# A change to a kernel

A Trainium2 kernel in Tile for eight cores. Each change is traced through the code before it is run; then its result is given, and at the end why.

## The inputs

From the reference program:

~~~python
kernel_name = 'mk_adaln_ffn_d1_seqx_r2_a36507'
~~~

The reference program's inputs, by name, type and shape, before any split over the cores:

~~~text
x: bfloat16 [4, 1024, 1024]
fside_BxSxS_0: bfloat16 [4, 1024, 1024]
cond_512: bfloat16 [4, 256]
L0_cond_w: bfloat16 [1024]
L0_cond_u: bfloat16 [1024]
L0_ffn_weight: bfloat16 [1024, 1024]
L0_ffn_bias: bfloat16 [1024]
~~~

## The kernel

This version passes the check below.

~~~python
from contextlib import ExitStack
from concourse import mybir, bass
from concourse.libnrt import PhysicalAddress, logical_to_physical_core_id, get_dma_mask_from_physical
from concourse.masks import make_identity
AF = mybir.ActivationFunctionType
OP = mybir.AluOpType
AX = mybir.AxisListType
ET = mybir.EngineType
BF = mybir.dt.bfloat16
F32 = mybir.dt.float32
CORES = ("core_a", "core_b", "hbm")
NB = 4
ORDER = """
c1 kca0 kcb0 eka0 cpe cw c2 ce cs ekb0 c3 cu wred wsg c7 wd
id0a0 ekva0 sd0a0 id0b0 ekvb0 sl2 wpe0 sd0b0 id10 wcp0 c4 sl0 wpe1 euk0 sd10 kc1
in00 kc2 wcp1 eukve0 c5 in10 c6 sn00 ent ek1 sn10 cde0 euk1 eukvo0 wbc ek2
ekm1 ekv2 euk2 cdo0 eukve1 ekv1 id01 lne0 eukvo2 id11 sd01 xb00 lno0 rqe0 cne0 xb10
sd11 rqo0 cno0 eukvo1 nme0 aek2 in01 nmo0 eukve2 in11 a2a0 sn01 tabS cde1 id02 sig0
cdo1 id12 g00 in02 sn11 sig1 g10 f0a0 sig2 sd02 f1a0 sig3 sd12 f0b0 tabE o00
f1b0 lne1 snd00 sn02 lno1 cne1 rqe1 nme1 cno1 xb02 rqo1 in12 nmo1 xb12 sl3 cde2
a2a1 sn12 cdo2 lne2 xb13 o10 lno2 g01 cne2 snd10 xb01 rqo2 cno2 kc3 rqe2 g11
nmo2 f0a1 ek3 nme2 xb03 a2a2 f0b1 ekv3 aek3 o01 xb11 f1a1 id03 euk3 id13 snd01
g12 f1b1 g02 in03 sd03 in13 o11 eukvo3 f0a2 snd11 sd13 f0b2 eukve3 sn03 cde3 o02
cdo3 lne3 snd02 f1xa2 sn13 rqe3 cne3 lno3 rqo3 cno3 nme3 f1xb2 nmo3 f1ya2 a2a3 o1x2
f1yb2 snd1x2 o1y2 snd1y2 g03 g13 wm f0xa3 f0xb3 f0ya3 o0x3 f0yb3 snd0x3 f1xa3 o0y3 f1xb3
snd0y3 f1ya3 o1x3 f1yb3 snd1x3 o1y3 snd1y3
""".split()
ENGINE = """
wred:S wsg:V sl2:S wcp0:V c4:G sl0:S wcp1:S eukve0:V eukvo0:G ekv2:V eukve1:G ekv1:V
eukvo2:V xb00:G xb10:G eukvo1:G eukve2:G id02:V id12:V g00:V g10:G xb02:G xb12:G sl3:S
xb13:G g01:V xb01:V g11:G xb03:G ekv3:V xb11:G id03:V id13:V g12:V g02:G eukvo3:G
eukve3:G g03:V g13:V
"""
EUK = 'dass'
INJ_DVE = '23'
K4 = True
XPE = ''
LATE = '123'
WARM = 8
PD = ''
Q2 = '1'
E30 = 10686474581524.463
def input_shard_spec():
    return {
        "x": (None, CORES, None),
        "fside_BxSxS_0": (None, None, CORES),
        "L0_cond_w": (CORES,),
        "L0_cond_u": (CORES,),
        "L0_ffn_weight": (CORES, None),
    }
def kernel(tc, ins, outs):
    nc = tc.nc
    V, S, G, T, SP = nc.vector, nc.scalar, nc.gpsimd, nc.tensor, nc.sync
    x, kv, cond = ins["x"], ins["fside_BxSxS_0"], ins["cond_512"]
    w, u = ins["L0_cond_w"], ins["L0_cond_u"]
    wt, bias = ins["L0_ffn_weight"], ins["L0_ffn_bias"]
    out = outs[0]
    groups = [list(range(8))]
    with (
        tc.sbuf_pool(name="const", bufs=1) as cp,
        tc.sbuf_pool(name="work", bufs=2) as wp,
        tc.psum_pool(name="ptr", bufs=2) as ptr,
        tc.psum_pool(name="pu", bufs=2) as pu,
        tc.psum_pool(name="pf", bufs=2) as pf,
        tc.psum_pool(name="po", bufs=2) as po,
    ):
        wall = cp.tile([128, 8, 1024], BF, name="wall")
        arecv = [cp.tile([128, 8, 128], BF, name=f"arecv{b}") for b in range(NB)]
        quarters = {"2": Q2, "3": "01"}
        names = [
            [f"{h}{q}" for h in "01" for q in ("xy" if h in quarters.get(str(b), "") else " ")] for b in range(NB)
        ]
        names = [[nm.strip() for nm in ns] for ns in names]
        pieces = [
            [(512 * int(nm[0]) + 256 * (nm[1:] == "y"), 256 if nm[1:] else 512) for nm in ns] for ns in names
        ]
        orecv = [
            [cp.tile([128, 7, n], BF, name=f"orecv{b}_{lo}") for lo, n in pieces[b]] for b in range(NB)
        ]
        vts = [cp.tile([128, 2, n], BF, name=f"vt{i}") for i, n in enumerate((512, 512, 1024))]
        vt = [vts[0][:, :, :], vts[1][:, :, :], vts[2][:, :, 0:512], vts[2][:, :, 512:1024]]
        xt = [cp.tile([128, 8, 128], BF, name=f"xt{b}") for b in range(NB)]
        xrow = [cp.tile([128, 1024], BF, name=f"xrow{b}") for b in range(NB)]
        wsb = wp.tile([128, 1024], BF, name="wsb", tag="at")
        condr = cp.tile([NB, 256], BF, name="condr")
        wu = cp.tile([128, 2], BF, name="wu")
        biasb = cp.tile([128, 1024], BF, name="biasb")
        def load_xrow(b):
            SP.dma_start(out=xrow[b][:], in_=x[b])
        with tc.manual_schedule(engines={ET.SP, ET.Activation}):
            SP.dma_start(out=condr[:], in_=cond[:, :])
            for i, (lo, n) in enumerate(((0, 1), (1, 1), (2, 2))):
                SP.dma_start_transpose(out=vts[i][:], in_=kv[lo : lo + n].rearrange("b (m e) c -> (b m) (e c)", e=2))
            for b in range(NB):
                if str(b) not in XPE:
                    SP.dma_start_transpose(out=xt[b][:], in_=x[b])
            S.preload_act_table_set("natural_log_exp_and_others")
            S.dma_start(out=wu[:, 0:1], in_=w[:].rearrange("(c o) -> c o", o=1))
            S.dma_start(out=wu[:, 1:2], in_=u[:].rearrange("(c o) -> c o", o=1))
            S.dma_start(out=wsb[:], in_=wt[:, :])
            for b in map(int, XPE):
                load_xrow(b)
            SP.dma_start(out=biasb[:], in_=bias[:].rearrange("(o f) -> o f", o=1).broadcast_to([128, 1024]))
            for b in range(NB):
                if str(b) not in XPE + LATE:
                    load_xrow(b)
        pid = SP.partition_id()
        ident = cp.tile([128, 128], BF, name="ident")
        make_identity(nc, ident[:])
        def small(name, n=NB, p=128):
            return cp.tile([p, n], F32, name=name)
        ones, sums, sdiag = small("ones", 128, NB), small("sums", 1, NB), small("sdiag", NB, NB)
        tf, dec, dec2, fac, lnfac, cap, lnf, lna = (small(n) for n in ("tf", "dec", "dec2", "fac", "lnfac", "cap", "lnf", "lna"))
        half1, slackb, uf, eu, kcap, ew, e1, tiny, thirty, lnhalf, asum, al2 = (
            small(n, 1) for n in ("half1", "slackb", "uf", "eu", "kcap", "ew", "e1", "tiny", "thirty", "lnhalf", "asum", "al2")
        )
        diag = [cp.tile([128, 128], BF, name=f"diag{b}") for b in range(NB)]
        power = [ident, diag[0]] + [cp.tile([128, 128], BF, name=f"power{i}") for i in (2, 3) if K4]
        dec4 = small("dec4")
        sgn = wp.tile([128, 1024], BF, name="sgn", tag="euk")
        wdiag = cp.tile([128, 128], BF, name="wdiag")
        wmine = cp.tile([128, 1024], BF, name="wmine")
        dummy = cp.tile([128, 256], BF, name="dummy")
        xb = [[cp.tile([128, 512], F32, name=f"xb{b}{h}") for h in range(2)] for b in range(NB)]
        aek = {}
        for b in map(int, INJ_DVE):
            aek[b] = [cp.tile([128, 513], BF, name=f"aek{b}{e}") for e in range(2)]
            G.memset(aek[b][0][:, 512:513], 0.0)
            G.memset(aek[b][1][:, 0:1], 0.0)
        engine = {n: {"S": S, "V": V, "G": G}[e] for n, e in (p.split(":") for p in ENGINE.split())}
        st = [dict(v=vt[b]) for b in range(NB)]
        g = {}
        ops = {}
        with (
            tc.manual_schedule(engines={ET.Activation, ET.PE, ET.DVE, ET.Pool, ET.SP}),
            ExitStack() as stack,
        ):
            def ent():
                cc = g["cc"] = stack.enter_context(
                    tc.collective(
                        replica_groups=groups,
                        shared_outs=[wall[:]] + [t[:] for t in arecv] + [t[:] for ts in orecv for t in ts],
                        sems=1 + NB + sum(len(p) for p in pieces) + 3,
                    )
                )
                g["sw"], g["sa"], g["so"], g["loc"] = cc.sems[0], cc.sems[1 : 1 + NB], cc.sems[1 + NB : -3], cc.sems[-3:]
            sent = []
            def warm(n, pool=po, **kw):
                ps = pool.tile([128, 512], F32, **kw) if kw else pool.tile([128, 512], F32, name="pout")
                for _ in range(n):
                    T.matmul(ps[:, 0:256], dummy[:, 0:128], dummy[:], start=True, stop=True)
            def c1():
                V.tensor_reduce(sums[:], condr[:], AX.X, OP.add)
                V.tensor_scalar(sdiag[:], ident[0:NB, 0:NB], sums[:, 0:1], None, OP.mult)
            def cpe():
                g["pc"] = pu.tile([128, NB], F32, name="pc", tag="u")
                T.matmul(g["pc"][:], ones[:], sdiag[:], start=True, stop=True)
            def cw():
                S.activation(ew[:], wu[:, 0:1], AF.Exp)
                S.activation(e1[:], ew[:], AF.Exp, scale=-1.0, bias=lnhalf[:, 0:1])
            def c2():
                V.tensor_scalar(tf[:], g["pc"][:], -1.0, 80.0, OP.mult, OP.min)
            def ce():
                S.activation(tf[:], tf[:], AF.Exp)
            def c3():
                V.tensor_scalar(tf[:], tf[:], 1.0, None, OP.add)
                V.reciprocal(tf[:], tf[:])
                V.tensor_scalar(dec[:], tf[:], 1.0, e1[:, 0:1], OP.add, OP.mult)
                V.tensor_scalar(diag[0][:], ident[:], dec[:, 0:1], None, OP.mult)
                V.tensor_tensor(dec2[:], dec[:], dec[:], OP.mult)
                if K4:
                    V.tensor_scalar(power[2][:], ident[:], dec2[:, 0:1], None, OP.mult)
                    V.tensor_scalar(power[3][:], ident[:], dec2[:, 0:1], dec[:, 0:1], OP.mult, OP.mult)
                    V.tensor_tensor(dec4[:], dec2[:], dec2[:], OP.mult)
            def cs():
                V.tensor_copy(uf[:], wu[:, 1:2])
                V.tensor_scalar(slackb[:], uf[:], -1.0, 30.0, OP.mult, OP.add)
                V.tensor_scalar(kcap[:], slackb[:], 30.0, 88.0, OP.max, OP.min)
            def cu():
                S.activation(eu[:], uf[:], AF.Exp)
            def c4():
                eng = engine["c4"]
                eng.tensor_scalar(fac[:], tf[:], 0.2, 0.8, OP.mult, OP.add)
                eng.tensor_scalar(cap[:], fac[:], 1e8, None, OP.mult)
                for b in range(1, NB):
                    eng.tensor_scalar(diag[b][:], ident[:], dec[:, b : b + 1], None, OP.mult)
            def c7():
                S.activation(lnf[:], tf[:], AF.Ln, scale=0.5, bias=half1[:, 0:1])
            def c6():
                V.tensor_scalar(lna[:], lnf[:], ew[:, 0:1], None, OP.subtract)
            def c5():
                S.activation(lnfac[:], fac[:], AF.Ln)
            def wred():
                if engine["wred"] is S:
                    S.activation(wmine[:], wsb[:], AF.Abs, accum_out=asum[:, 0:1])
                else:
                    V.tensor_reduce(asum[:], wsb[:], AX.X, OP.add, apply_absolute_value=True)
            def wsg():
                engine["wsg"].tensor_scalar(sgn[:], wsb[:], 0.0, 0.5, OP.is_ge, OP.subtract)
            def wd():
                V.tensor_scalar(al2[:], asum[:], 2.0 / 1024.0, None, OP.mult)
                V.tensor_scalar(wdiag[:], ident[:], al2[:, 0:1], None, OP.mult)
            def wpe(h):
                g[h] = po.tile([128, 512], F32, name="pout")
                for i in range(4):
                    cb = h * 4 + i
                    T.matmul(g[h][:, i * 128 : (i + 1) * 128], sgn[:, cb * 128 : (cb + 1) * 128], wdiag[:], start=True, stop=True)
            def wcp(h):
                cols = slice(h * 512, (h + 1) * 512)
                if engine[f"wcp{h}"] is S:
                    S.activation(wmine[:, cols], g[h][:], AF.Copy)
                else:
                    V.tensor_copy(wmine[:, cols], g[h][:])
            def wbc():
                cc = g["cc"]
                inc = cc.remote_dma_broadcast_einops(wall[:], wmine[:], remote_sem=g["sw"], repeat="R p f -> S p R f")
                cc.wait_inc(g["sw"], inc, acquire=[wall[:]])
            def sig_t(b):
                pt = st[b]["sigt"] = ptr.tile([128, 8, 128], BF, name="pt")
                for j in range(8):
                    T.transpose(pt[:, j, :], xrow[b][:, j * 128 : (j + 1) * 128], ident[:])
            def sigmoid(b):
                S.activation(xt[b][:], st[b]["sigt"][:] if str(b) in XPE else xt[b][:], AF.Sigmoid)
            def kc0(h):
                kc = st[0][f"kc{h}"] = cp.tile([128, 2, 256], BF, name=f"kc0{h}")
                V.tensor_scalar(kc[:], vt[0][:, :, 256 * h : 256 * h + 256], 30.0, None, OP.min)
            def ek0(h):
                ek = st[0][f"ek{h}"] = cp.tile([128, 2, 256], BF, name=f"ek0{h}")
                S.activation(ek[:], st[0][f"kc{h}"][:], AF.Exp)
            def ekv0(h):
                if h == 0:
                    st[0]["ekv"] = wp.tile([128, 2, 512], BF, name="ekv", bufs=3)
                cols = slice(256 * h, 256 * h + 256)
                V.tensor_tensor(st[0]["ekv"][:, :, cols], st[0][f"ek{h}"][:], st[0]["v"][:, :, cols], OP.mult)
            def id00(h):
                ea, eb = st[0]["ek0"], st[0].get("ek1")
                up = st[0][f"ud0{h}"] = pu.tile([128, 512], F32, name="up", tag="u")
                cur = ea if h == 0 else eb
                T.matmul(up[:, 0:256], ident[:], cur[:, 0, :], start=True, stop=False)
                if h == 1:
                    T.matmul(up[:, 0:1], diag[0][:], ea[:, 1, 255:256], start=False, stop=False)
                T.matmul(up[:, 1:256], diag[0][:], cur[:, 1, 0:255], start=False, stop=True)
            def sd00(h):
                a2 = dec2[:, 0:1].broadcast_to([128, 256])
                if h == 0:
                    st[0]["rd0"] = wp.tile([128, 512], BF, name="rd0")
                res = st[0]["rd0"]
                cols = slice(256 * h, 256 * h + 256)
                V.tensor_tensor_scan(
                    res[:, cols], a2, st[0][f"ud0{h}"][:, 0:256], 0.0 if h == 0 else res[:, 255:256], OP.mult, OP.add
                )
            def id10():
                ea, eb = st[0]["ek0"], st[0]["ek1"]
                up = st[0]["ud1"] = pu.tile([128, 512], F32, name="up", tag="u")
                T.matmul(up[:, 0:256], ident[:], ea[:, 1, :], start=True, stop=False)
                T.matmul(up[:, 256:512], ident[:], eb[:, 1, :], start=False, stop=False)
                T.matmul(up[:, 0:255], diag[0][:], ea[:, 0, 1:256], start=False, stop=False)
                T.matmul(up[:, 255:511], diag[0][:], eb[:, 0, :], start=False, stop=True)
            def by4(t):
                return [t[:, r % 2, r // 2 :: 2] for r in range(4)]
            def mac(out_ap, i, src, start=False, stop=False):
                T.matmul(out_ap, power[i][:], src, start=start, stop=stop)
            def k4_id00(h):
                xs = by4(st[0][f"ek{h}"])
                up = st[0][f"ud0{h}"] = pu.tile([128, 512], F32, name="up", tag="u")
                mac(up[:, 0:128], 0, xs[0], start=True)
                if h == 1:
                    before = by4(st[0]["ek0"])
                    for i in (1, 2, 3):
                        mac(up[:, 0:1], i, before[4 - i][:, 127:128])
                for i in (1, 2, 3):
                    mac(up[:, 1:128], i, xs[4 - i][:, 0:127], stop=i == 3)
            def k4_sd00(h):
                if h == 0:
                    st[0]["rd0"] = wp.tile([128, 512], BF, name="rd0")
                res = st[0]["rd0"]
                V.tensor_tensor_scan(
                    res[:, 128 * h : 128 * h + 128],
                    dec4[:, 0:1].broadcast_to([128, 128]),
                    st[0][f"ud0{h}"][:, 0:128],
                    0.0 if h == 0 else res[:, 127:128],
                    OP.mult,
                    OP.add,
                )
            def k4_id10():
                xa, xc = by4(st[0]["ek0"]), by4(st[0]["ek1"])
                up = st[0]["ud1"] = pu.tile([128, 512], F32, name="up", tag="u")
                mac(up[:, 0:128], 0, xa[3], start=True)
                mac(up[:, 128:256], 0, xc[3])
                for i in (1, 2, 3):
                    mac(up[:, 0:127], i, xa[i - 1][:, 1:128])
                    mac(up[:, 127:255], i, xc[i - 1], stop=i == 3)
            def k4_inject(back):
                xs = by4(st[0]["ekv"])
                up = st[0][f"un{back}"] = pu.tile([128, 512], F32, name="up", tag="u")
                mac(up[:, 0:256], 0, xs[3 if back else 0], start=True)
                for i in (1, 2, 3):
                    if back:
                        mac(up[:, 0:255], i, xs[i - 1][:, 1:256], stop=i == 3)
                    else:
                        mac(up[:, 1:256], i, xs[4 - i][:, 0:255], stop=i == 3)
            def k4_scan(nm, back):
                res = st[0][f"r{nm}{back}"] = wp.tile([128, 512], BF, name=f"r{nm}{back}")
                step = -1 if back else 1
                V.tensor_tensor_scan(
                    res[:, 0:256][:, ::step],
                    dec4[:, 0:1].broadcast_to([128, 256]),
                    st[0][f"u{nm}{back}"][:, 0:256][:, ::step],
                    0.0,
                    OP.mult,
                    OP.add,
                )
            def k4_combine(nm, e):
                ctr = st[0]["euk"][:, e, :] if nm == "d" else st[0][f"eukv{e}"][:]
                ps = st[0][f"c{nm}{e}"] = pf.tile([128, 512], F32, name="ps", tag="f")
                mac(ps[:], 0, ctr, start=True)
                for r in (e, e + 2):
                    o = ps[:, r // 2 :: 2]
                    for i in (1, 2):
                        if nm == "n":
                            mac(o, abs(r - i), by4(st[0]["ekv"])[i])
                        else:
                            mac(o[:, 0:128], abs(r - i), by4(st[0]["ek0"])[i])
                            mac(o[:, 128:256], abs(r - i), by4(st[0]["ek1"])[i])
                    mac(o, r, st[0][f"r{nm}0"][:, 0:256])
                    mac(o, 3 - r, st[0][f"r{nm}1"][:, 0:256], stop=r == e + 2)
            def front_kc(b):
                st[b]["kc"] = wp.tile([128, 2, 512], BF, name="kc")
                V.tensor_scalar(st[b]["kc"][:], st[b]["v"][:], kcap[:, 0:1] if EUK[b] == "a" else 30.0, None, OP.min)
            def front_ek(b):
                st[b]["ek"] = st[b]["E"] = wp.tile([128, 2, 512], BF, name="E")
                S.activation(st[b]["ek"][:], st[b]["kc"][:], AF.Exp)
            def front_ekm(b):
                st[b]["ek"] = wp.tile([128, 2, 512], BF, name="ekm", bufs=1)
                V.tensor_scalar(st[b]["ek"][:], st[b]["E"][:], E30, None, OP.min)
            def front_aek(b):
                S.activation(aek[b][0][:, 0:512], st[b]["kc"][:, 0, :], AF.Exp, bias=lna[:, b : b + 1])
                S.activation(aek[b][1][:, 1:513], st[b]["kc"][:, 1, :], AF.Exp, bias=lna[:, b : b + 1])
            def front_ekv(b):
                st[b]["ekv"] = wp.tile([128, 2, 512], BF, name="ekv", bufs=3)
                engine[f"ekv{b}"].tensor_tensor(st[b]["ekv"][:], st[b]["ek"][:], st[b]["v"][:], OP.mult)
            def front_sl(b):
                st[b]["sl"] = wp.tile([128, 2, 512], F32, name="slack", bufs=2)
                if engine[f"sl{b}"] is V:
                    V.tensor_scalar(st[b]["sl"][:], st[b]["v"][:], uf[:, 0:1], 30.0, OP.add, OP.min)
                else:
                    S.activation(st[b]["sl"][:], st[b]["v"][:], AF.Relu, scale=-1.0, bias=slackb[:, 0:1])
            def front_euk(b):
                st[b]["euk"] = wp.tile([128, 2, 512], BF, name="euk", tag="euk")
                if EUK[b] == "a":
                    V.tensor_scalar(st[b]["euk"][:], st[b]["E"][:], eu[:, 0:1], E30, OP.mult, OP.min)
                elif engine[f"sl{b}"] is V:
                    S.activation(st[b]["euk"][:], st[b]["sl"][:], AF.Exp)
                else:
                    S.activation(st[b]["euk"][:], st[b]["sl"][:], AF.Exp, scale=-1.0, bias=thirty[:, 0:1])
            def front_eukv(b, e):
                st[b][f"eukv{e}"] = wp.tile([128, 512], BF, name=f"eukv{e}")
                engine[f"eukv{'eo'[e]}{b}"].tensor_tensor(st[b][f"eukv{e}"][:], st[b]["euk"][:, e, :], st[b]["v"][:, e, :], OP.mult)
            SRC = {"d": "ek", "n": "ekv"}
            def inject(b, nm, back):
                if b == 0 and (nm == "d" or K4):
                    return (k4_id10() if K4 else id10()) if nm == "d" else k4_inject(back)
                d, src = diag[b][:], st[b][SRC[nm]]
                if nm == "d" and b in aek:
                    up = st[b][f"u{nm}{back}"] = wp.tile([128, 512], BF, name=f"ub{back}")
                    eng = engine[f"id{back}{b}"]
                    if back:
                        eng.tensor_tensor(up[:], src[:, 1, :], aek[b][0][:, 1:513], OP.add)
                    else:
                        eng.tensor_tensor(up[:], src[:, 0, :], aek[b][1][:, 0:512], OP.add)
                    return
                up = pu.tile([128, 512], F32, name="up", tag="u")
                if not back:
                    T.matmul(up[:], ident[:], src[:, 0, :], start=True, stop=False)
                    T.matmul(up[:, 1:512], d, src[:, 1, 0:511], start=False, stop=True)
                else:
                    T.matmul(up[:], ident[:], src[:, 1, :], start=True, stop=False)
                    T.matmul(up[:, 0:511], d, src[:, 0, 1:512], start=False, stop=True)
                st[b][f"u{nm}{back}"] = up
            def scan(b, nm, back):
                if b == 0 and K4:
                    return k4_scan(nm, back)
                a2 = dec2[:, b : b + 1].broadcast_to([128, 512])
                up = st[b][f"u{nm}{back}"]
                res = wp.tile([128, 512], BF, name=f"r{nm}{back}")
                if not back:
                    V.tensor_tensor_scan(res[:], a2, up[:], 0.0, OP.mult, OP.add)
                else:
                    V.tensor_tensor_scan(res[:, ::-1], a2, up[:, ::-1], 0.0, OP.mult, OP.add)
                st[b][f"r{nm}{back}"] = res
            def combine(b, nm, e):
                if b == 0 and K4:
                    return k4_combine(nm, e)
                d = diag[b][:]
                ctr = st[b]["euk"][:, e, :] if nm == "d" else st[b][f"eukv{e}"][:]
                fe, bo = st[b][f"r{nm}0"], st[b][f"r{nm}1"]
                onto = nm == "d" and str(b) in PD
                if onto:
                    ps = st[b][f"pd{e}"]
                else:
                    ps = pf.tile([128, 512], F32, name="ps", tag="f")
                    T.matmul(ps[:], ident[:], ctr, start=True, stop=False)
                T.matmul(ps[:], d if e else ident[:], fe[:], start=False, stop=False, skip_group_check=onto)
                T.matmul(ps[:], ident[:] if e else d, bo[:], start=False, stop=True, skip_group_check=onto)
                st[b][f"c{nm}{e}"] = ps
            def centre(b, e):
                ps = st[b][f"pd{e}"] = pf.tile([128, 512], F32, name="ps", tag="f")
                src = st[b]["sl"][:, e, :]
                if engine[f"sl{b}"] is V:
                    S.activation(ps[:], src, AF.Exp)
                else:
                    S.activation(ps[:], src, AF.Exp, scale=-1.0, bias=thirty[:, 0:1])
            def ln(b, e):
                st[b][f"ln{e}"] = wp.tile([128, 512], F32, name=f"ln{e}", bufs=1)
                S.activation(st[b][f"ln{e}"][:], st[b][f"cd{e}"][:], AF.Ln, bias=tiny[:, 0:1])
            def rq(b, e):
                st[b][f"rq{e}"] = wp.tile([128, 512], BF, name=f"rq{e}")
                S.activation(st[b][f"rq{e}"][:], st[b][f"ln{e}"][:], AF.Exp, scale=-1.0, bias=lnfac[:, b : b + 1])
            def num(b, e):
                if "at" not in st[b]:
                    st[b]["at"] = wp.tile([128, 8, 128], BF, name="at", tag="at")
                atv = st[b]["at"][:].rearrange("c s q -> c (s q)").rearrange("c (m e) -> c e m", e=2)
                V.scalar_tensor_tensor(atv[:, e, :], st[b][f"rq{e}"][:], cap[:, b : b + 1], st[b][f"cn{e}"][:], OP.min, OP.mult)
            def a2a(b):
                cc, sa = g["cc"], g["sa"]
                inc = cc.remote_dma_broadcast_einops(arecv[b][:], st[b]["at"][:], remote_sem=sa[b], rearrange="R p S q -> S p R q")
                cc.wait_inc(sa[b], inc, acquire=[arecv[b][:]])
                if b == 0:
                    for c in map(int, LATE):
                        G.memset(xrow[c][0:1, 0:1], 0.0)
                        load_xrow(c)
            def xbias(b, h):
                cols = slice(h * 512, (h + 1) * 512)
                engine[f"xb{h}{b}"].tensor_tensor(xb[b][h][:], xrow[b][:, cols], biasb[:, cols], OP.add)
            def gate(b, h):
                st[b][f"am{h}"] = wp.tile([128, 4, 128], BF, name=f"am{h}")
                blk = slice(4 * h, 4 * h + 4)
                engine[f"g{h}{b}"].tensor_tensor(st[b][f"am{h}"][:], arecv[b][:, blk, :], xt[b][:, blk, :], OP.mult)
            def ffn(b, i, part):
                lo, n = pieces[b][i]
                if part == 0:
                    st[b][f"po{i}"] = po.tile([128, 512], F32, name="pout")
                for r in range(4 * part, 4 * part + 4):
                    T.matmul(
                        st[b][f"po{i}"][:, 0:n],
                        st[b][f"am{part}"][:, r % 4, :],
                        wall[:, lo // 128 : (lo + n) // 128, r * 128 : (r + 1) * 128],
                        start=r == 0,
                        stop=r == 7,
                    )
            def ffn_out(b, i):
                lo, n = pieces[b][i]
                h, c = lo // 512, lo % 512
                ob = st[b][f"ob{i}"] = cp.tile([128, n], BF, name=f"ob{b}_{i}")
                V.tensor_tensor(ob[:], st[b][f"po{i}"][:, 0:n], xb[b][h][:, c : c + n], OP.add)
            def send(b, i):
                lo, n = pieces[b][i]
                cc, so, loc = g["cc"], g["so"], g["loc"]
                k = len(sent)
                sem, ob, dst_t = so[sum(len(p) for p in pieces[:b]) + i], st[b][f"ob{i}"], orecv[b][i]
                for arm in tc.SwitchCoreId([ET.Pool], n=128):
                    rank = arm.logical % 8
                    base = arm.logical - rank
                    node = arm.node_id_4
                    if rank == 0:
                        inc = 0
                        for r in range(1, 8):
                            src = logical_to_physical_core_id(base + r, node)
                            inc += bin(get_dma_mask_from_physical(src, arm.pa.phys)).count("1")
                        cc.wait_entry_barrier(synchronizes=[])
                        cc.wait_inc(sem, inc, acquire=[dst_t[:]])
                    else:
                        dst = PhysicalAddress.from_phys(logical_to_physical_core_id(base, node), node_id=node)
                        mask = get_dma_mask_from_physical(arm.pa.phys, dst.phys)
                        if k >= 3:
                            settle(k - 3, mask)
                        cc.remote_dma(
                            dst_t[:, rank - 1, :],
                            ob[:],
                            remote_sem=sem,
                            pid=dst.pnc,
                            routing_id=dst.rid,
                            dma_engine_mask=mask,
                            local_sem=loc[k % 3],
                        )
                sent.append(ob)
                ov = out[b].rearrange("(r q) o -> q r o", q=128)[:, :, lo : lo + n]
                with tc.If(pid == 0):
                    SP.dma_start(out=ov[:, 0, :], in_=ob[:])
                    SP.dma_start(out=ov[:, 1:8, :], in_=dst_t[:])
            def settle(k, mask):
                g["cc"].wait_inc(g["loc"][k % 3], bin(mask).count("1"), block_collective=True)
            def settle_all():
                for arm in tc.SwitchCoreId([ET.Pool], n=128):
                    rank = arm.logical % 8
                    if rank:
                        dst = PhysicalAddress.from_phys(
                            logical_to_physical_core_id(arm.logical - rank, arm.node_id_4), node_id=arm.node_id_4
                        )
                        mask = get_dma_mask_from_physical(arm.pa.phys, dst.phys)
                        for k in range(len(sent) - 3, len(sent)):
                            settle(k, mask)
            for f in (c1, cpe, cw, c2, ce, c3, cs, cu, c4, c5, c6, c7, wred, wsg, wd, wbc, ent):
                ops[f.__name__] = f
            ops["wm"] = lambda: warm(WARM, pu, name="up", tag="u")
            ops["tabS"] = lambda: S.preload_act_table_set("sigmoid_and_others")
            ops["tabE"] = lambda: S.preload_act_table_set("natural_log_exp_and_others")
            def add(name, f, *args):
                ops[name] = lambda: f(*args)
            for h in range(2):
                add(f"wpe{h}", wpe, h)
                add(f"wcp{h}", wcp, h)
                for nm, f in (("kc", kc0), ("ek", ek0), ("ekv", ekv0), ("id0", k4_id00 if K4 else id00), ("sd0", k4_sd00 if K4 else sd00)):
                    add(f"{nm}{'ab'[h]}0", f, h)
            for b in range(NB):
                for nm, f in (
                    ("kc", front_kc), ("ek", front_ek), ("ekv", front_ekv),
                    ("ekm", front_ekm), ("aek", front_aek), ("sl", front_sl), ("euk", front_euk), ("X", sig_t), ("sig", sigmoid), ("a2a", a2a),
                ):
                    add(f"{nm}{b}", f, b)
                for h in range(2):
                    e = "eo"[h]
                    for nm in "dn":
                        add(f"i{nm}{h}{b}", inject, b, nm, h)
                        add(f"s{nm}{h}{b}", scan, b, nm, h)
                        add(f"c{nm}{e}{b}", combine, b, nm, h)
                    for nm, f in (("eukv", front_eukv), ("ln", ln), ("rq", rq), ("nm", num)):
                        add(f"{nm}{e}{b}", f, b, h)
                    for nm, f in (("g", gate), ("xb", xbias)):
                        add(f"{nm}{h}{b}", f, b, h)
                    add(f"pd{e}{b}", centre, b, h)
                for i, nm in enumerate(names[b]):
                    add(f"o{nm}{b}", ffn_out, b, i)
                    add(f"snd{nm}{b}", send, b, i)
                    add(f"f{nm}a{b}", ffn, b, i, 0)
                    add(f"f{nm}b{b}", ffn, b, i, 1)
            V.memset(dummy[:], 0.0)
            V.memset(lnhalf[:], -0.6931471805599453)
            V.memset(tiny[:], 1e-19)
            V.memset(half1[:], 0.5)
            V.memset(thirty[:], 30.0)
            V.memset(ones[:], 1.0)
            warm(14)
            for name in ORDER:
                ops[name]()
            settle_all()
~~~

## The check

Each version is built for the chip and then run in the instruction-level simulator with its race detector on. The run must end, and the outputs must be finite and agree with the reference within bounds. A version can fail by a data race, a semaphore race, a deadlock, NaN or inf, wrong values, a read of memory that it has not written, or a refusal by the build. The simulator fills memory that was never written with NaN and refuses most reads of bytes that still belong to an earlier tile. Tile gives a tile its slot at its first write; tiles of one tag take their slots in the order in which the code first writes them, while other ready work may be reordered; a deadlock over slots is found when the kernel is built. The race detector takes semaphore waits and drains, with what follows from them, as order. Queue order serves between TensorE's matmuls and transposes, except in the row-tile case below; on another engine it does not order a compute instruction's write after an earlier compute instruction's read, whatever the distance. It also counts as data races, when nothing orders them, two engines on one PSUM bank and 32-partition quadrant, reads included; two matmuls from different row tiles of one tiling mode into one bank and quadrant; and two Pool instructions in which different Q7 cores both read or both write the same 16 partitions, the cores being counted from each operand's start partition. A wait on an engine's compute instruction covers its earlier compute instructions. Most reads of SBUF or PSUM bytes last written under another tensor's name are refused, padding included.

## Change 1, to the kernel above

~~~diff
--- before.py
+++ after.py
@@ -11,32 +11,32 @@
 CORES = ("core_a", "core_b", "hbm")
 NB = 4
 ORDER = """
-c1 kca0 kcb0 eka0 cpe cw c2 ce cs ekb0 c3 cu wred wsg c7 wd
-id0a0 ekva0 sd0a0 id0b0 ekvb0 sl2 wpe0 sd0b0 id10 wcp0 c4 sl0 wpe1 euk0 sd10 kc1
-in00 kc2 wcp1 eukve0 c5 in10 c6 sn00 ent ek1 sn10 cde0 euk1 eukvo0 wbc ek2
-ekm1 ekv2 euk2 cdo0 eukve1 ekv1 id01 lne0 eukvo2 id11 sd01 xb00 lno0 rqe0 cne0 xb10
-sd11 rqo0 cno0 eukvo1 nme0 aek2 in01 nmo0 eukve2 in11 a2a0 sn01 tabS cde1 id02 sig0
-cdo1 id12 g00 in02 sn11 sig1 g10 f0a0 sig2 sd02 f1a0 sig3 sd12 f0b0 tabE o00
-f1b0 lne1 snd00 sn02 lno1 cne1 rqe1 nme1 cno1 xb02 rqo1 in12 nmo1 xb12 sl3 cde2
-a2a1 sn12 cdo2 lne2 xb13 o10 lno2 g01 cne2 snd10 xb01 rqo2 cno2 kc3 rqe2 g11
-nmo2 f0a1 ek3 nme2 xb03 a2a2 f0b1 ekv3 aek3 o01 xb11 f1a1 id03 euk3 id13 snd01
-g12 f1b1 g02 in03 sd03 in13 o11 eukvo3 f0a2 snd11 sd13 f0b2 eukve3 sn03 cde3 o02
-cdo3 lne3 snd02 f1xa2 sn13 rqe3 cne3 lno3 rqo3 cno3 nme3 f1xb2 nmo3 f1ya2 a2a3 o1x2
-f1yb2 snd1x2 o1y2 snd1y2 g03 g13 wm f0xa3 f0xb3 f0ya3 o0x3 f0yb3 snd0x3 f1xa3 o0y3 f1xb3
-snd0y3 f1ya3 o1x3 f1yb3 snd1x3 o1y3 snd1y3
+c1 kca0 cpe cw c2 kcb0 ce cs eka0 ekb0 c3 sl0 c7 kc1 cu id0a0
+ekva0 ekvb0 sd0a0 id0b0 sd0b0 wred wd kc2 c4 id10 kc3 euk0 c5 wsg in00 c6
+wpe1 ek1 sd10 eukvo0 wpe0 sn00 ek2 ekm1 cde0 eukve0 wcp1 ek3 wcp0 ent in10 lne0
+ekv3 id01 aek2 euk1 wbc eukvo1 sn10 cdo0 rqe0 sd01 id11 lno0 xb10 ekv1 rqo0 cne0
+xb00 eukve1 tabS in01 nme0 sig0 cno0 sd11 ekv2 sig2 nmo0 in11 a2a0 id02 cde1 sig1
+id12 sn01 cdo1 sig3 in02 g00 tabE g10 sn11 f0a0 lne1 f0b0 rqe1 sd02 lno1 cne1
+o00 rqo1 cno1 snd00 nme1 f1a0 sl2 nmo1 xb11 a2a1 sd12 f1b0 euk2 xb01 eukve2 in12
+aek3 o10 g11 snd10 cde2 g01 lne2 cdo2 sn02 id03 rqe2 f0a1 sn12 lno2 id13 rqo2
+f0b1 sd03 cne2 eukvo2 sl3 o01 cno2 snd01 nme2 euk3 f1a1 nmo2 eukve3 sd13 f1b1 a2a2
+o11 in03 xb13 cde3 eukvo3 snd11 g02 in13 g12 lne3 sn03 xb02 f0a2 rqe3 f0b2 sn13
+xb12 cdo3 o02 cne3 xb03 snd02 lno3 cno3 rqo3 nme3 f1xa2 nmo3 f1xb2 a2a3 f1ya2 o1x2
+f1yb2 snd1x2 g03 o1y2 wm f0xa3 g13 snd1y2 f0ya3 f0xb3 f0yb3 o0x3 o0y3 snd0x3 f1xa3 snd0y3
+f1ya3 f1xb3 f1yb3 o1x3 o1y3 snd1x3 snd1y3
 """.split()
 ENGINE = """
-wred:S wsg:V sl2:S wcp0:V c4:G sl0:S wcp1:S eukve0:V eukvo0:G ekv2:V eukve1:G ekv1:V
-eukvo2:V xb00:G xb10:G eukvo1:G eukve2:G id02:V id12:V g00:V g10:G xb02:G xb12:G sl3:S
-xb13:G g01:V xb01:V g11:G xb03:G ekv3:V xb11:G id03:V id13:V g12:V g02:G eukvo3:G
-eukve3:G g03:V g13:V
+sl0:S wred:S c4:G wsg:V eukvo0:G eukve0:G wcp1:V wcp0:V ekv3:V eukvo1:V xb10:G ekv1:V
+xb00:G eukve1:V ekv2:G id02:V id12:G g00:V g10:G sl2:S xb11:G xb01:G eukve2:V g11:V
+g01:V id03:G id13:G eukvo2:G sl3:S eukve3:G xb13:G eukvo3:V g02:V g12:V xb02:G xb12:G
+xb03:V g03:V g13:G
 """
 EUK = 'dass'
 INJ_DVE = '23'
 K4 = True
 XPE = ''
 LATE = '123'
-WARM = 8
+WARM = 3
 PD = ''
 Q2 = '1'
 E30 = 10686474581524.463
~~~

### Trace

Step 1. The diff, hunk by hunk.
- ORDER is rewritten as a whole. The functions are unchanged. What moves is the program order of each engine's queue, and so the places of the first writes of rotating tags, among them `kc`, `E`, `ekv`, `euk`, `slack`, `at`, `ub*` in `wp` (bufs=2, `ekv` 3), `u` in `pu`, `f` in `pf`, `pout` in `po` (2 each).
- ENGINE is rewritten. `ekv3` stays on V, `ekv2` moves from V to G, `wcp0` and `wcp1` are on V, `eukve0` moves to G, `id02` is V, `id12`, `id03` and `id13` are G, and `sl0`, `sl2` and `sl3` stay on S.
- WARM goes from 8 to 3: the `wm` filler matmuls into `pu` tag `u`. No shape changes.

Step 2. Definitions before uses in the first two ORDER lines. `sl0` reads `slackb`, written by `cs` earlier. `c7` reads `tf` after `c3`. `id0a0` uses `power[2]` and `power[3]` from `c3`. `c5` reads `fac` after `c4` (G). `wsg` precedes `wpe1`, and `wd` follows `wred`. `c6` reads `lnf` from `c7` and precedes `aek2`. `wpe1` before `wpe0` is only a swap of two `pout` tiles, each copied by its own `wcp`. Each read has an earlier writer.

Step 3. PSUM tag `u`, two slots: `pc`, `id0a0`, `id0b0` (after `c2`), `id10` (after `sd0a0`), `in00` (after `sd0b0`), `in10` (after `sd10` and `sn00`), `id01` (after `sn00`), `id11` (after `sd01`), `in01` with only `id11` live, `in11` after `sd11`. Later, `in02` comes after `sn01` and `in12` after `sn11`; `in03` and `in13` come after `sn02` and `sn12`; `wm` follows `sn13`. Never more than two tiles are live in program order.

Step 4. PSUM tags `f` and `pout`. `cne0` follows `lne0` and `lno0`; `cde1` and `cdo1` follow `nme0` and `nmo0`. `cne3` precedes `lno3`, but `lne3` has already freed `cde3`'s bank, so two are live. For `pout`, `f0xa3` and `f0ya3` follow `o1x2` and `o1y2`; the interleaved groups lie in different banks, so a `start=r == 0` in one clears no bits of the other. Nothing sticks there.

Step 5. Engine legality of the moved ops. `id12`, `id03` and `id13` on G take the `b in aek` branch: SBUF inputs `src`, `aek`, and an SBUF output `wp.tile(... name=f"ub{back}")`. `eukve0`, `ekv2`, `xb*` and `g*` on G also touch only SBUF. `wcp` reads PSUM, and it is on V. The Trainium skill's PSUM page bars only GpSimd from PSUM, so no operand is illegal.

Step 6. Tag `kc`, two slots: `kc1`, `kc2`, `kc3`. `kc3` (V, second line) comes before `ek1`, the only reader of the `kc1` tile. Question: can S reach `ek1` while V stands at `kc3`? After `wred`, S has `euk0` (reads `slack` and `thirty`, and takes a first `euk` slot), then `c5` (reads `fac`, written by G in `c4` from `tf`), then `ek1`. None needs a V result issued after `kc3`. S runs `ek1`, the slot is freed and V goes on: a stall, with no cycle.

Step 7. Tag `euk`, two slots: `euk0`, `sgn`, `euk1`. `euk1` (V) comes before `cdo0`, which still reads `euk0`. The other slot holds `sgn`, whose readers `wpe1` and `wpe0` are earlier on PE, so a slot becomes free without `cdo0`.

Step 8. Tag `E`, from `wp.tile([128, 2, 512], BF, name="E")` with no `bufs`, hence the pool's `bufs=2`. Only `front_ek` writes it, for b = 1, 2, 3; batch 0 uses `cp` tiles. The relevant ORDER is:
`wpe1 ek1 sd10 eukvo0 wpe0 sn00 ek2 ekm1 cde0 eukve0 wcp1 ek3 wcp0 ent in10 lne0 / ekv3 id01 aek2 euk1 ...`
First trip: `ek1` takes slot 0. Second: `ek2` takes slot 1. Third: `ek3` needs slot 0 or slot 1 back.

Step 9. Who holds slot 0? For b = 1, `EUK[1]` is `a`, so `front_euk` runs `V.tensor_scalar(st[b]["euk"][:], st[b]["E"][:], eu[:, 0:1], E30, ...)`. E of batch 1 is therefore read by `ekm1` and again by `euk1`, both on V. `ekm1` precedes `ek3`; `euk1` follows it. Slot 0 is free only after `euk1`.

Step 10. Who holds slot 1? `EUK[2]` is `s`, with no `ekm2` in ORDER, so `st[2]["ek"]` is the E tile itself. Its readers are `ekv2` (G), `id02` (V: `src[:, 0, :]`) and `id12` (G: `src[:, 1, :]`). `ekv2` and `id02` are in the next ORDER line and `id12` after that. `id02` is behind `euk1` on V, so slot 1 is free later than slot 0.

Step 11. V's queue from `ek3` on: `wcp1`, `wcp0`, then `ekv3`, then `euk1`. ENGINE gives `ekv3:V`, and `front_ekv` reads `st[b]["ek"][:]`. For b = 3 that is the E tile written by `ek3`, since no `ekm3` exists. So `ekv3` cannot start before `ek3` has written.

Step 12. Question: is there a cycle, or can V pass `ekv3`? The block is `tc.manual_schedule(engines={ET.Activation, ET.PE, ET.DVE, ET.Pool, ET.SP})`, which names both S and V, and the engine queues are in order. S: `ek3` waits for a slot of `E`, earliest after `euk1`. V: `euk1` is queued behind `ekv3`. V: `ekv3` waits for `ek3`. The cycle closes as `ek3` → `euk1` → `ekv3` → `ek3`. Neither other engine breaks it: G's `ekv2` alone does not free slot 1, since `id02` is on V behind the same `ekv3`. In the earlier order `ek3` stood after `euk1`, `ekv2`, `id02` and `id12`, so the chain was absent.

Step 13. Remaining places. `ekv` has three slots, and four tiles in the order `ekv0`, `ekv3`, `ekv1`, `ekv2`; `ekv2` needs `ekv0` gone, whose last reader `cno0` is earlier. `slack`: `sl0`, `sl2`, `sl3` rotate after `euk0`. `at`: `at1` takes the slot of `wsb`, read by `wred` and `wsg` before it. WARM only shortens the filler. No second fault appears here.

Step 14. Weighing. The cycle over tag `E` does not depend on timing: two slots, three tiles, and the only reads that could free one stand behind a reader of the third on V. It is met while the schedule is being built, before any value, race or PSUM access can be judged. The forecast is a slot deadlock found by the build. The residual doubt is whether the manual schedule would let `euk1` pass `ekv3`, which no printed line suggests.

Verdict before the run: it deadlocks (chance of passing: 3 in 100).

### Result

The version deadlocked.

~~~text
concourse.bass_interp.DeadlockException: Deadlock detected!
Tile E_362 (needed by I-363, InstActivation from kernel.py::332) is waiting for a slot of tag 'E' (without tag= or offset=, a tile's tag is its name) of pool 'work' (bufs=2); all of that tag's slots are held by E_328, E_341.
Tile up_408 (needed by I-409, InstMatmult from kernel.py::377) is waiting for a slot of tag 'u' of pool 'pu' (bufs=2); all of that tag's slots are held by up_368, up_377.
If the tiles on a line above must be live at the same time, raise bufs= for their tag or give some of them another tag.
Core 0, ins I-374, InstActivation from kernel.py::415 deadlocked waiting for instruction I-363, InstActivation from kernel.py::332 to start in instruction I-374
Core 0, ins I-376, InstTensorTensor from kernel.py::341 deadlocked waiting for instruction I-363, InstActivation from kernel.py::332 to complete in instruction I-376
Core 0, ins I-380, InstActivation from kernel.py::337 deadlocked waiting for instruction I-374, InstActivation from kernel.py::415 to start in instruction I-380
Core 0, ins I-381, InstActivation from kernel.py::338 deadlocked waiting for instruction I-380, InstActivation from kernel.py::337 to start in instruction I-381
Core 0, ins I-383, InstTensorScalarPtr from kernel.py::351 deadlocked waiting for instruction I-376, InstTensorTensor from kernel.py::341 to start in instruction I-383
Core 0, ins I-387, InstTensorTensor from kernel.py::358 deadlocked waiting for instruction I-383, InstTensorScalarPtr from kernel.py::351 to complete in instruction I-387
Core 0, ins I-389, InstTensorScalarPtr from kernel.py::305 deadlocked waiting for instruction I-387, InstTensorTensor from kernel.py::358 to start in instruction I-389
Core 0, ins I-405, InstActivation from kernel.py::418 deadlocked waiting for instruction I-374, InstActivation from kernel.py::415 to complete in instruction I-405
[cut]
~~~

## Trying a fix

Step 12 found this cycle: E_362 waits at I-363 (`ek3`) while E_328 and E_341 hold tag `E`; I-376 is `ekv3`, and I-383 behind it is `euk1`, E_328's last reader. Placing `ekv3` after `euk1` frees that slot and keeps the early `ek3`.

~~~diff
--- before.py
+++ after.py
@@ -15,5 +15,5 @@
 ekva0 ekvb0 sd0a0 id0b0 sd0b0 wred wd kc2 c4 id10 kc3 euk0 c5 wsg in00 c6
 wpe1 ek1 sd10 eukvo0 wpe0 sn00 ek2 ekm1 cde0 eukve0 wcp1 ek3 wcp0 ent in10 lne0
-ekv3 id01 aek2 euk1 wbc eukvo1 sn10 cdo0 rqe0 sd01 id11 lno0 xb10 ekv1 rqo0 cne0
+id01 aek2 euk1 ekv3 wbc eukvo1 sn10 cdo0 rqe0 sd01 id11 lno0 xb10 ekv1 rqo0 cne0
 xb00 eukve1 tabS in01 nme0 sig0 cno0 sd11 ekv2 sig2 nmo0 in11 a2a0 id02 cde1 sig1
 id12 sn01 cdo1 sig3 in02 g00 tabE g10 sn11 f0a0 lne1 f0b0 rqe1 sd02 lno1 cne1
~~~

`euk1` needs only `E` of batch 1, `eu` and the slot of `sgn`, freed by `wpe0`; none stands behind `ek3`. Then `ek3` runs, and `ekv3` follows. Tag `ekv` still takes `ekv0`, `ekv3`, `ekv1`, `ekv2`, with `cno0` freeing a slot. The wait on `up_408` should vanish with its cause, since V reaches `sd01`. A later fault that the deadlock hid remains the main risk; a recount of `u`, `f`, `pout` and `at` shows none. Chance of passing: 84 in 100.

The patched version passed the check.

The passing run confirms that moving `ekv3` behind `euk1` opens the cycle and that no second fault was hidden; the patched version was not run on a chip. The patch cures the fault and gives up only the early place of `ekv3`. The forecast's "since V reaches `sd01`" names the wrong scan: I-409 is `id11`, whose slot comes from `sn10`. Its "needs only" leaves out `wcp1` and `wcp0`, ahead on V.

## Why change 1 failed

A slot returns only after all readers of its tile. For at least one of the held slots, none of those readers may stand, on an in-order queue, behind a reader of the tile waiting for the slot. The rule comes from the code and the message. Before the change, ORDER had `euk1`, `ekv2`, `id02` and `id12` ahead of `ek3`, and `ekv3` after it, so both slots could come back without a reader of the third tile.

On a chip. The build stops while the instructions are being ordered, so no program exists and nothing reaches a chip.

The trace in hindsight. Steps 8 to 12 decided it, by the true cause, and the patched version bears them out: with `euk1` ahead of `ekv3` on V, `ek3` may stay early.

Two steps are false in a detail. Step 5 says that the PSUM page "bars only GpSimd from PSUM"; the page bars DMA as well, and gives TensorE no read of it. The moved ops on G touch only SBUF, so the step's conclusion stands. Step 11: "V's queue from `ek3` on: `wcp1`, `wcp0`"; ORDER has `wcp1 ek3 wcp0`, so from `ek3` on V holds `wcp0`, `ekv3`, `euk1`. The cycle does not depend on it.

The recount of the other slot orders (`kc`, `euk`, `ekv`, `at`, `u`, `f`, `pout`) agrees, and the run passed with them. The `u` line in the message does not contradict step 3, since program order fits two slots.

Step 14 left open whether `euk1` might pass `ekv3`; the message settles that it did not.

To carry over. When instructions are reordered under a manual schedule, list for each tag with N slots the readers of each tile on every engine; the write of tile N+1 must not depend on a release that stands, directly or through waits on other queues, behind a reader of tile N+1.
